# Moving the class token's variance, Newton and normalise steps later in the head-mixing loop, and the first two value projections earlier

A Trainium2 kernel in raw Bass, reviewed for correctness before it was run.

## The reference

~~~python
import numpy as np
import jax
import jax.numpy as jnp
def _softmax(x, axis=-1):
    return jax.nn.softmax(x, axis=axis)
def _gelu(x):
    return jax.nn.gelu(x, approximate=True)
def _silu(x):
    return jax.nn.silu(x)
def _sigmoid(x):
    return jax.nn.sigmoid(x)
def _layernorm(x, axis=-1, eps=1e-05):
    m = jnp.mean(x, axis=axis, keepdims=True)
    v = jnp.var(x, axis=axis, keepdims=True)
    return (x - m) / jnp.sqrt(v + eps)
def _scatter_add(tgt, idx, src, axis=0):
    return tgt.at[idx].add(src)
def _segment_sum(src, seg, n):
    return jax.ops.segment_sum(src, seg, n)
kernel_name = 'mk_vit_tower_cls_d1_tok_img1024_r4_1208ae'
def setup_inputs(seed: int=0):
    np.random.seed(seed)
    _w = jnp.asarray
    def _rec_inputs():
        import jax
        import jax.numpy as jnp
        _rk = jax.random.key(seed)
        x = 7.22013e-05 + 1.00017 * jax.random.normal(jax.random.fold_in(_rk, 1), (8, 64, 256, 4), jnp.float32)
        cls_tok = 0.02 * jax.random.normal(jax.random.fold_in(_rk, 5), (1, 1, 256), jnp.float32)
        return (x, cls_tok)
    x, cls_tok = _rec_inputs()
    def _L0_tok_setup():
        import jax, jax.numpy as jnp
        import numpy as np
        B, F, L, H, D = (8, 64, 256, 4, 64)
        MODEL = H * F
        WIN = 128
        def _local_mask():
            m = np.ones((L, L), dtype=bool)
            m = np.tril(m, WIN - 1)
            m = np.triu(m, -(WIN - 1))
            return jnp.asarray(m)
        def _flatten(y):
            n = y.shape[0]
            return y.transpose(0, 2, 3, 1).reshape(n, L, -1)
        key = jax.random.key(seed)
        ks = jax.random.split(key, 12)
        s = lambda n: 1.0 / np.sqrt(n)
        xav = np.sqrt(6.0 / (L + L))
        return {'x': jax.random.normal(ks[0], (B, F, L, H), jnp.float32), 'Wq_w': jax.random.normal(ks[1], (D, F), jnp.float32) * s(F), 'Wq_b': jnp.zeros((D,), jnp.float32), 'Wk_w': jax.random.normal(ks[2], (D, F), jnp.float32) * s(F), 'Wk_b': jnp.zeros((D,), jnp.float32), 'Wv_w': jax.random.normal(ks[3], (D, F), jnp.float32) * s(F), 'Wv_b': jnp.zeros((D,), jnp.float32), 'w_bias': jax.random.uniform(ks[4], (L, L), jnp.float32, -xav, xav), 'out_w': jax.random.normal(ks[5], (H * D, MODEL), jnp.float32) * s(H * D), 'out_b': jnp.zeros((MODEL,), jnp.float32), 'ln_g': jnp.ones((MODEL,), jnp.float32), 'ln_b': jnp.zeros((MODEL,), jnp.float32), 'local_mask': _local_mask()}
    _L0_tok_all = _L0_tok_setup()
    _L0_tok_in = {k: v for k, v in _L0_tok_all.items() if k in ('Wq_w', 'Wq_b', 'Wk_w', 'Wk_b', 'Wv_w', 'Wv_b', 'w_bias', 'out_w', 'out_b', 'ln_g', 'ln_b', 'local_mask')}
    del _L0_tok_all
    def _L0_attn_setup():
        import jax, jax.numpy as jnp
        import numpy as np
        HEADS = 16
        DIM_HEAD = 64
        LN_EPS = 0.001
        key = jax.random.key(seed)
        ks = jax.random.split(key, 4)
        B, N, D = (8, 128, 256)
        inner = HEADS * DIM_HEAD
        return {'x': jax.random.normal(ks[0], (B, N, D), dtype=jnp.float32), 'w_qkv': jax.random.normal(ks[1], (D, 3 * inner), dtype=jnp.float32) * D ** (-0.5), 'reattn_w': jax.random.normal(ks[2], (HEADS, HEADS), dtype=jnp.float32), 'ln_gamma': jnp.ones((HEADS,), dtype=jnp.float32), 'ln_beta': jnp.zeros((HEADS,), dtype=jnp.float32), 'w_out': jax.random.normal(ks[3], (inner, D), dtype=jnp.float32) * inner ** (-0.5), 'b_out': jnp.zeros((D,), dtype=jnp.float32)}
    _L0_attn_all = _L0_attn_setup()
    _L0_attn_in = {k: v for k, v in _L0_attn_all.items() if k in ('w_qkv', 'reattn_w', 'ln_gamma', 'ln_beta', 'w_out', 'b_out')}
    del _L0_attn_all
    def _L0_ffn_setup():
        import jax, jax.numpy as jnp
        import numpy as np
        HIDDEN = 256
        INNER = 1024
        def _weight_quant(w):
            scale = 1.0 / jnp.clip(jnp.mean(jnp.abs(w)), 1e-05)
            wq = jnp.clip(jnp.round(w * scale), -1.0, 1.0) / scale
            return w + jax.lax.stop_gradient(wq - w)
        def _act_quant(x):
            scale = 127.0 / jnp.clip(jnp.max(jnp.abs(x), axis=-1, keepdims=True), 1e-05)
            xq = jnp.clip(jnp.round(x * scale), -128.0, 127.0) / scale
            return x + jax.lax.stop_gradient(xq - x)
        def _bitlinear(x, w):
            return jnp.einsum('bsi,oi->bso', _act_quant(x), _weight_quant(w))
        key = jax.random.key(seed)
        k0, k1, k2, k3 = jax.random.split(key, 4)
        x = jax.random.normal(k0, (4, 512, HIDDEN), dtype=jnp.float32)
        w_gate = jax.random.normal(k1, (INNER, HIDDEN), dtype=jnp.float32) / np.sqrt(HIDDEN)
        w_up = jax.random.normal(k2, (INNER, HIDDEN), dtype=jnp.float32) / np.sqrt(HIDDEN)
        w_down = jax.random.normal(k3, (HIDDEN, INNER), dtype=jnp.float32) / np.sqrt(INNER)
        return {'x': x, 'w_gate': w_gate, 'w_up': w_up, 'w_down': w_down}
    _L0_ffn_all = _L0_ffn_setup()
    _L0_ffn_in = {k: v for k, v in _L0_ffn_all.items() if k in ('w_gate', 'w_up', 'w_down')}
    del _L0_ffn_all
    return {'x': x, 'cls_tok': cls_tok, 'L0_tok_Wq_w': _L0_tok_in['Wq_w'], 'L0_tok_Wq_b': _L0_tok_in['Wq_b'], 'L0_tok_Wk_w': _L0_tok_in['Wk_w'], 'L0_tok_Wk_b': _L0_tok_in['Wk_b'], 'L0_tok_Wv_w': _L0_tok_in['Wv_w'], 'L0_tok_Wv_b': _L0_tok_in['Wv_b'], 'L0_tok_w_bias': _L0_tok_in['w_bias'], 'L0_tok_out_w': _L0_tok_in['out_w'], 'L0_tok_out_b': _L0_tok_in['out_b'], 'L0_tok_ln_g': _L0_tok_in['ln_g'], 'L0_tok_ln_b': _L0_tok_in['ln_b'], 'L0_tok_local_mask': _L0_tok_in['local_mask'], 'L0_attn_w_qkv': _L0_attn_in['w_qkv'], 'L0_attn_reattn_w': _L0_attn_in['reattn_w'], 'L0_attn_ln_gamma': _L0_attn_in['ln_gamma'], 'L0_attn_ln_beta': _L0_attn_in['ln_beta'], 'L0_attn_w_out': _L0_attn_in['w_out'], 'L0_attn_b_out': _L0_attn_in['b_out'], 'L0_ffn_w_gate': _L0_ffn_in['w_gate'], 'L0_ffn_w_up': _L0_ffn_in['w_up'], 'L0_ffn_w_down': _L0_ffn_in['w_down']}
def reference(x, cls_tok, L0_tok_Wq_w, L0_tok_Wq_b, L0_tok_Wk_w, L0_tok_Wk_b, L0_tok_Wv_w, L0_tok_Wv_b, L0_tok_w_bias, L0_tok_out_w, L0_tok_out_b, L0_tok_ln_g, L0_tok_ln_b, L0_tok_local_mask, L0_attn_w_qkv, L0_attn_reattn_w, L0_attn_ln_gamma, L0_attn_ln_beta, L0_attn_w_out, L0_attn_b_out, L0_ffn_w_gate, L0_ffn_w_up, L0_ffn_w_down):
    import jax
    import jax.numpy as jnp
    def _L0_tok_ref(x, Wq_w, Wq_b, Wk_w, Wk_b, Wv_w, Wv_b, w_bias, out_w, out_b, ln_g, ln_b, local_mask):
        import jax, jax.numpy as jnp
        import numpy as np
        B, F, L, H, D = (8, 64, 256, 4, 64)
        MODEL = H * F
        WIN = 128
        def _local_mask():
            m = np.ones((L, L), dtype=bool)
            m = np.tril(m, WIN - 1)
            m = np.triu(m, -(WIN - 1))
            return jnp.asarray(m)
        def _flatten(y):
            n = y.shape[0]
            return y.transpose(0, 2, 3, 1).reshape(n, L, -1)
        def proj(w, b):
            y = jnp.einsum('nclh,dc->ndlh', x, w) + b[None, :, None, None]
            return _flatten(y)
        q = proj(Wq_w, Wq_b)
        k = proj(Wk_w, Wk_b)
        v = proj(Wv_w, Wv_b)
        wb = w_bias * local_mask.astype(w_bias.dtype)
        ew = jnp.exp(wb)
        ek = jnp.exp(k)
        num = jnp.einsum('ts,nsd->ntd', ew, ek * v)
        den = jnp.einsum('ts,nsd->ntd', ew, ek)
        y = jax.nn.sigmoid(q) * num / den
        h = y @ out_w + out_b + _flatten(x)
        mu = jnp.mean(h, axis=-1, keepdims=True)
        var = jnp.mean(jnp.square(h - mu), axis=-1, keepdims=True)
        return (h - mu) * jax.lax.rsqrt(var + 1e-05) * ln_g + ln_b
    def _L0_attn_ref(x, w_qkv, reattn_w, ln_gamma, ln_beta, w_out, b_out):
        import jax, jax.numpy as jnp
        import numpy as np
        HEADS = 16
        DIM_HEAD = 64
        LN_EPS = 0.001
        B, N, D = x.shape
        H, dh = (HEADS, DIM_HEAD)
        scale = dh ** (-0.5)
        qkv = x @ w_qkv
        q, k, v = jnp.split(qkv, 3, axis=-1)
        to_heads = lambda t: t.reshape(B, N, H, dh).transpose(0, 2, 1, 3)
        q, k, v = (to_heads(q), to_heads(k), to_heads(v))
        dots = jnp.einsum('bhid,bhjd->bhij', q, k) * scale
        attn = jax.nn.softmax(dots, axis=-1)
        attn = jnp.einsum('bhij,hg->bgij', attn, reattn_w)
        mean = jnp.mean(attn, axis=1, keepdims=True)
        var = jnp.var(attn, axis=1, keepdims=True)
        attn = (attn - mean) * jax.lax.rsqrt(var + LN_EPS)
        attn = attn * ln_gamma[None, :, None, None] + ln_beta[None, :, None, None]
        out = jnp.einsum('bhij,bhjd->bhid', attn, v)
        out = out.transpose(0, 2, 1, 3).reshape(B, N, H * dh)
        return out @ w_out + b_out
    def _L0_ffn_ref(x, w_gate, w_up, w_down):
        import jax, jax.numpy as jnp
        import numpy as np
        HIDDEN = 256
        INNER = 1024
        def _weight_quant(w):
            scale = 1.0 / jnp.clip(jnp.mean(jnp.abs(w)), 1e-05)
            wq = jnp.clip(jnp.round(w * scale), -1.0, 1.0) / scale
            return w + jax.lax.stop_gradient(wq - w)
        def _act_quant(x):
            scale = 127.0 / jnp.clip(jnp.max(jnp.abs(x), axis=-1, keepdims=True), 1e-05)
            xq = jnp.clip(jnp.round(x * scale), -128.0, 127.0) / scale
            return x + jax.lax.stop_gradient(xq - x)
        def _bitlinear(x, w):
            return jnp.einsum('bsi,oi->bso', _act_quant(x), _weight_quant(w))
        gate = jax.nn.silu(_bitlinear(x, w_gate))
        up = _bitlinear(x, w_up)
        return _bitlinear(gate * up, w_down)
    h = _L0_tok_ref(x, L0_tok_Wq_w, L0_tok_Wq_b, L0_tok_Wk_w, L0_tok_Wk_b, L0_tok_Wv_w, L0_tok_Wv_b, L0_tok_w_bias, L0_tok_out_w, L0_tok_out_b, L0_tok_ln_g, L0_tok_ln_b, L0_tok_local_mask)
    h = jnp.concatenate([jnp.broadcast_to(cls_tok, (h.shape[0], 1, h.shape[2])), h], axis=1)
    h = h + _L0_attn_ref(_layernorm(h, axis=-1), L0_attn_w_qkv, L0_attn_reattn_w, L0_attn_ln_gamma, L0_attn_ln_beta, L0_attn_w_out, L0_attn_b_out)
    h = h + _L0_ffn_ref(_layernorm(h, axis=-1), L0_ffn_w_gate, L0_ffn_w_up, L0_ffn_w_down)
    return h
_drawn_inputs = setup_inputs
def setup_inputs(seed=0):
    import zlib
    import numpy as np
    out = dict(_drawn_inputs(seed))
    spreads = {'L0_tok_Wq_b': (0.0, 0.412),
     'L0_tok_Wk_b': (0.0, 0.8),
     'L0_tok_Wv_b': (0.0, 0.1),
     'L0_tok_out_b': (0.0, 0.1),
     'L0_tok_ln_g': (1.0, 0.2),
     'L0_tok_ln_b': (0.0, 0.1),
     'L0_attn_ln_gamma': (1.0, 0.2),
     'L0_attn_ln_beta': (0.0, 0.1),
     'L0_attn_b_out': (0.0, 0.8)}
    factors = {'L0_tok_w_bias': 8.0, 'L0_ffn_w_gate': 7.611, 'L0_ffn_w_up': 7.805, 'L0_ffn_w_down': 7.834}
    for name, (base, spread) in spreads.items():
        noise = np.random.default_rng([zlib.crc32(name.encode()), seed]).standard_normal(out[name].shape)
        drawn = base * np.exp(spread * noise) if base else spread * noise
        out[name] = jnp.asarray(drawn.astype(out[name].dtype))
    for name, factor in factors.items():
        out[name] = (out[name] * factor).astype(out[name].dtype)
    return out
~~~

## The kernel before

This version passed the check below.

Parts that the change does not touch are left out, as marked.

~~~python
from contextlib import ExitStack
import concourse.bass as bass
from concourse import mybir
F32 = mybir.dt.float32
BF16 = mybir.dt.bfloat16
U8 = mybir.dt.uint8
U32 = mybir.dt.uint32
ALU = mybir.AluOpType
ACT = mybir.ActivationFunctionType
AX = mybir.AxisListType.X
P = 128
B = 8
T = 256
TT = T // P
M = 256
MC = M // P
F = 64
H = 16
DH = 64
HP = H // 2
INNER = H * DH
QG = 8
IB = P // QG
GH = 4
NGRP = H // GH
AW = T + 2
CQ, ONE = P, P + 1
NMIX = TT * 2 * 2
NO = HP // 2
FI = 1024
FK = FI // P
SCALE = float(DH) ** -0.5
EPS_TOK = 1e-5
EPS_LN = 1e-5
EPS_RE = 1e-3
QMAX = 127.0
QEPS = 1e-5
ROUND = 1.5 * 2.0 ** 23
# ... lines 39 to 44 left out
class Stage:
# ... lines 46 to 49 left out
    def at(self, b, step):
        return b * self.n + self.order[step]
    def before(self, b, step):
        return b * self.n + self.order[step] - 1
def is_(b, n):
    return isinstance(b, int) and b == n
def build(nc, t):
    with ExitStack() as ctx:
        def sb(name, shape, dt=F32):
            return ctx.enter_context(nc.sbuf_tensor(name, shape, dt))
        def sem(name):
            return ctx.enter_context(nc.semaphore(name))
# ... lines 62 to 170 left out
        big = [ctx.enter_context(nc.psum_tensor(f"big{i}", [P, 1024], F32)) for i in range(3)]
        bank = [big[2][:, 0:512], big[2][:, 512:1024]]\
            + [ctx.enter_context(nc.psum_tensor(f"bank{i}", [P, 512], F32)) for i in (2, 3)]
        def mix_place(n):
            return big[(n + 2) % 3]
        def o_bank(it, g):
            return bank[(2, 3)[g % 2] if it == 0 else g % 2]
        bank3_bf = bank[3][:, :].bitcast(BF16)
        big0_bf = big[0][:, :].bitcast(BF16)
# ... lines 180 to 200 left out
            "mean", "meanc", "wsc", "qc", "kc", ("ukp", 0), ("uk", 0), ("ukp", 1), ("uk", 1), ("uqp", 0),
            ("uq", 0), ("uqp", 1), ("uq", 1), "scp", "scr", "scd", "scc", "vg", "vb", "vbt", "z", "one_col"])
        setup_act = stage("setup_act", ["ew"])
        setup_pe = stage("setup_pe", ["ct", "q", "k", "tot", "v", "z"])
        setup_pool = stage("setup_pool", ["crs"] + [(x, i) for i in range(3) for x in ("r", "w", "c")])
        pairs, grps, mixes = range(HP), range(NGRP), range(NMIX)
        pe_a = stage("pe_a", [("kv", 0), ("kv", 1), "q", "den", "num", "h", "xt"])
        act_a = stage("act_a", [("ek", 0), ("ek", 1), "tanh", "xt"])
        dve_a = stage("dve_a", [("kv", 0), ("kv", 1), "rd", "t", "y", "h1", ("st", 0), ("st", 1), ("ag", 0),
                                ("ag", 1), "ve", ("n", 0), ("n", 1), ("st2", 0), ("st2", 1), ("ag2", 0),
                                ("ag2", 1), "ve2", ("n2", 0), ("n2", 1)])
        pool_a = stage("pool_a", ["res", ("ekv", 0), ("ekv", 1), "rs", "g", "b", "rs2"])
        pool_h = stage("pool_h", ["hold"])
        pool_x = stage("pool_x", ["xnv"])
        pool_r = stage("pool_r", [x for n in mixes for x in [(y, n) for y in ("x", "yy", "w")]
                                  + (["qx", "qyy", "qw", "cyy", "cw"] if n == 2 else [])])
        pe_s = stage("pe_s", [("qk", 0), "class", ("s", 0), ("qk", 1)]
                     + [x for p in pairs[1:] for x in ([("qk", p + 1)] if p < HP - 1 else []) + [("s", p)]] + ["pt"])
        act_s = stage("act_s", [("q", 0)] + [x for p in pairs for x in
                      ([("q", p + 1)] if p < HP - 1 else []) + [("e", p)] + ([("eck", p // 2)] if p % 2 else [])
                      ] + ["eq"])
        finish = ["tot", "r", "pck", ("p", 0)]
        dve_s = stage("dve_s", ["sck", "sq", "mq", "nq"]
                      + [x for p in pairs for x in
                         [("mx", p), ("nb", p)]
                         + ([("d", p // 2)] if p % 2 else [])
                         + ([(f, p // 2 - 1) for f in finish] if p and p % 2 == 0 else [])
                         + ([(("p", 1), p // 2 - 1)] if p > 2 and p % 2 else [])]
                      + [(f, NGRP - 1) for f in finish + [("p", 1)]] + ["rq", "pq", "pckt"])
        pool_s = stage("pool_s", ["pcc"])
        r_order, sq_order, a_order = [], [("sq", 0), ("ln", 0), ("ex", 0), "qs", "cs", ("sq", 1)], [("v", 0)]
        for n in mixes:
            r_order += [("r", n)] + {2: ["ca"], 3: ["cv"]}.get(n, [])
            if n:
                sq_order += ([("sq", n + 1)] if n < NMIX - 1 else []) + [("ln", n), ("ex", n)]\
                    + (["cx", "cln", "cex", "qln", "qex"] if n == 2 else [])
            a_order += ([("v", n + 1)] if 0 < n < NMIX - 1 else [])\
                + {4: ["qn3", "cn3", "qa", "ca"]}.get(n, [])\
                + [("n3", n), ("a", n)] + {0: [("v", 1)], 1: ["qv"]}.get(n, [])
        pe_r, act_r, dve_r = stage("pe_r", r_order), stage("act_r", sq_order), stage("dve_r", a_order)
        o_steps = [("o", it, g) for it in range(TT) for g in range(NO)]
        pe_o = stage("pe_o", o_steps[:NO] + [("out", 0)] + o_steps[NO:] + [("out", 1)])
        act_o = stage("act_o", [x for g in range(NO) for x in (("ob", g), ("o", 0, g))] + o_steps[NO:])
        dve_o = stage("dve_o", [("h3", 0), ("h3", 1)])
        pool_o = stage("pool_o", ["oc", "ac"])
        pe_v = stage("pe_v", [(tt, hf) for tt in range(TT) for hf in range(2)])
        act_v = stage("act_v", [(tt, hf) for tt in range(TT) for hf in range(2)])
        ff = ffn_stages("f", TT)
        fc = ffn_stages("fc", 1)
        pe_c = stage("pe_c", ["out"])
        dve_c = stage("dve_c", ["h3"])
        mask_words = hq[:, 0:TT * T // 2].bitcast(U32)
        mask_raw = hq[:, 0:TT * T // 2].bitcast(U8).rearrange("p (c l) -> p c l", c=TT)
# ... lines 254 to 262 left out
        SETUP_MIXER = [
# ... lines 264 to 269 left out
        SETUP_SP = [
# ... lines 271 to 273 left out
        SETUP_ACT = [
# ... lines 275 to 277 left out
        SETUP_FFN = [(raw[i], t[n]) for i, n in enumerate(("gate_t", "up_t", "down_t"))]
# ... lines 279 to 281 left out
        def _(sp):
# ... lines 283 to 289 left out
            def regroup(b):
                for g in grps:
                    if g == 0:
                        if is_(b, 0):
                            sp.wait_ge(setup_pe.sem, setup_pe.at(0, "z"))
                        else:
                            sp.wait_ge(pe_r.sem, pe_r.at(b - 1, ("r", NMIX - 1)))
                    for j in range(GH):
# ... lines 298 to 301 left out
            def store(b):
                for tt in range(TT):
                    sp.wait_ge(ff["dve"].sem, ff["dve"].at(b, ("o", tt)))
                    sp.dma_start(out_d[b, 1 + tt * P:1 + (tt + 1) * P, :], h3[:, tt, :]).then_inc(s_out, 16)
            def iteration(b, do_scores, do_mixer):
                if do_scores:
                    regroup(b + 1)
# ... lines 309 to 332 left out
        def _(pe):
# ... lines 334 to 370 left out
            def mixer_turn(b):
                for tt in range(TT):
                    pe.wait_ge(dve_a.sem, dve_a.at(b, ("n2", tt)))
                    if tt == 0 and not is_(b, 0):
                        pe.wait_ge(dve_r.sem, dve_r.at(b - 1, "ca"))
                    for c in range(MC):
                        last = nc.tensor.transpose(bank[2][:, c * T + tt * P:c * T + (tt + 1) * P],
                                                   xn[:, tt, c * P:(c + 1) * P], ident[:])
                last.then_inc(pe_a.sem, 1)
            def scores(b, first_project=None):
# ... lines 381 to 395 left out
                def qk(p):
                    if p >= 2:
                        pe.wait_ge(act_s.sem, act_s.at(b, ("q", p - 2)))
                    elif p == 1:
                        if not is_(b, 0):
                            pe.wait_ge(dve_o.sem, dve_o.at(b - 1, ("h3", 0)))
                    elif not is_(b, 0):
                        pe.wait_ge(dve_r.sem, dve_r.at(b - 1, ("a", NMIX - 2)))
                    for two in range(2):
# ... lines 405 to 409 left out
                def dots(p):
                    pe.wait_ge(act_s.sem, act_s.at(b, ("q", p)))
                    if p >= 2:
                        pe.wait_ge(act_s.sem, act_s.at(b, ("e", p - 2)))
                    elif p == 1:
                        pe.wait_ge(dve_s.sem, dve_s.at(b, "sq"))
                    elif not is_(b, 0):
                        pe.wait_ge(dve_r.sem, dve_r.at(b - 1, ("a", NMIX - 1)))
                    for j in range(2):
# ... lines 419 to 437 left out
                    last = nc.tensor.transpose(bank[2][0:H, it * P:(it + 1) * P], pck[:, it, :], ident[:])
                last.then_inc(pe_s.sem, 1)
            def mix_class(b):
                pe.wait_ge(dve_s.sem, dve_s.at(b, "pckt"))
                pe.wait_ge(pool_s.sem, pool_s.at(b, "pcc"))
                if not is_(b, 0):
                    pe.wait_ge(dve_o.sem, dve_o.at(b - 1, ("h3", 1)))
                if not is_(b, B - 1):
                    pe.wait_ge(dve_a.sem, dve_a.at(b + 1, "h1"))
                for jt in range(TT):
                    mm(bank[2][:, jt * H:(jt + 1) * H], pq[:, jt * P:(jt + 1) * P], w_mix16[:],
                       start=True, stop=True)
                mm(bank[2][0:H, 64:64 + T + 1], w_mix16[:], pckt[:], start=True, stop=True).then_inc(pe_r.sem, 1)
            def class_variance(b):
                pe.wait_ge(act_r.sem, act_r.at(b, "cs"))
                if not is_(b, 0):
                    pe.wait_ge(ff["dve"].sem, ff["dve"].at(b - 1, ("o", 1)))
                else:
                    pe.wait_ge(act_v.sem, act_v.at(b, (0, 0)))
                mm(bank[3][:, 0:T + 1], ones[0:H, :], s257, start=True, stop=True).then_inc(pe_r.sem, 1)
            def mix_heads(b, n):
                it, jt, hf = group(n)
                if n >= 3:
                    pe.wait_ge(dve_r.sem, dve_r.at(b, ("a", n - 3)))
                elif n and not is_(b, 0):
                    pe.wait_ge(ff["dve"].sem, ff["dve"].at(b - 1, (("t", "hh")[n - 1], 1)))
                elif n == 0:
                    for s in s_sh:
                        pe.wait_ge(s, 16 * GH * (NGRP // 2) * (b + 1))
                    pe.wait_ge(act_s.sem, act_s.at(b, ("e", HP - 1)))
                    if not is_(b, B - 1):
                        pe.wait_ge(dve_a.sem, dve_a.at(b + 1, "y"))
                    else:
                        pe.wait_ge(act_o.sem, act_o.at(b - 1, ("o", 1, NO - 1)))
                for i in range(IB // 2):
                    last = mm(mix_place(n)[:, i * P:(i + 1) * P],
                              pg[:, hf * (IB // 2) + i, it * T + jt * P:it * T + (jt + 1) * P], w_mix[:],
                              start=True, stop=True)
                last.then_inc(pe_r.sem, 1)
            def values(b, tt, hf):
                if (tt, hf) == (0, 0):
                    pe.wait_ge(pool_x.sem, pool_x.at(b, "xnv"))
                    if not is_(b, 0):
                        pe.wait_ge(ff["dve"].sem, ff["dve"].at(b - 1, ("o", 0)))
                elif (tt, hf) == (0, 1):
                    pe.wait_ge(act_r.sem, act_r.at(b, "cln"))
                else:
                    before = (tt, 0) if hf else (tt - 1, 1)
                    pe.wait_ge(act_v.sem, act_v.at(b, before))
                for c in range(MC):
                    last = mm(bank[3][:, :], xnv[:, c, tt * P:(tt + 1) * P],
                              w_qkv[:, c, 2 * INNER + hf * 512:2 * INNER + (hf + 1) * 512],
                              start=(c == 0), stop=(c == MC - 1))
                last.then_inc(pe_v.sem, 1)
            def attend(b, it, g):
                cols = slice(0, P + 2) if it == 0 else mixed(it)
                n = cols.stop - cols.start
                if g == 0:
                    pe.wait_ge(dve_r.sem, dve_r.at(b, ("a", NMIX // 2 * (it + 1) - 1)))
                    if it == 0:
                        if is_(b, 0):
                            pe.wait_ge(setup_dve.sem, setup_dve.at(0, "one_col"))
                        pe.wait_ge(act_v.sem, act_v.at(b, (1, 1)))
                        if not is_(b, B - 1):
                            pe.wait_ge(act_a.sem, act_a.at(b + 1, "xt"))
                    elif not is_(b, B - 1) and not is_(b, B - 2):
                        pe.wait_ge(dve_a.sem, dve_a.at(b + 2, ("kv", 1)))
                if g >= 2:
# ... lines 506 to 514 left out
            def project(b, it):
                pe.wait_ge(act_o.sem, act_o.at(b, ("o", it, NO - 1)))
                if it == 1 and not is_(b, B - 1):
                    pe.wait_ge(dve_s.sem, dve_s.at(b + 1, "pckt"))
                    if not is_(b, B - 2):
# ... lines 520 to 524 left out
            def ffn(b, st, rows, tiles):
                def turn_x(tt):
                    if tt:
                        pe.wait_ge(st["dve"].sem, st["dve"].at(b, ("hh", tt - 1)))
                    elif st is fc:
                        pe.wait_ge(ff["dve"].sem, ff["dve"].at(B - 1, ("hh", 1)))
                    elif not is_(b, B - 1):
                        pe.wait_ge(act_s.sem, act_s.at(b + 1, ("e", HP - 2)))
                    pe.wait_ge(st["dve"].sem, st["dve"].at(b, ("q2", tt)))
# ... lines 534 to 537 left out
                def gate_up(tt):
                    pe.wait_ge(st["act"].sem, st["act"].at(b, ("xt", tt)))
                    if st is ff and tt == 0 and is_(b, 0):
                        pe.wait_ge(setup_pool.sem, setup_pool.at(0, ("c", 2)))
                    for k, w in enumerate((w_gate, w_up)):
                        if k and st is ff and tt == 0 and not is_(b, B - 1):
                            pe.wait_ge(act_s.sem, act_s.at(b + 1, ("e", HP - 1)))
                        for hf in range(2):
                            for c in range(MC):
                                last = mm(big[k][0:rows, hf * 512:(hf + 1) * 512], xqt[:, c, tt * P:tt * P + rows],
                                          w[:, c, hf * 512:(hf + 1) * 512], start=(c == 0), stop=(c == MC - 1))
                        last.then_inc(st["pe"].sem, 1)
                def turn_h(tt):
                    pe.wait_ge(st["dve"].sem, st["dve"].at(b, ("r2", tt)))
                    if tt and not is_(b, B - 1):
                        pe.wait_ge(act_v.sem, act_v.at(b + 1, (0, 0)))
                    elif tt:
                        pe.wait_ge(st["dve"].sem, st["dve"].at(b, ("o", tt - 1)))
                    elif st is fc:
                        pe.wait_ge(ff["dve"].sem, ff["dve"].at(B - 1, ("o", 1)))
                    for k in range(FK):
# ... lines 559 to 573 left out
            def setup_class_qk():
                pe.wait_ge(s_w, 16 * len(SETUP_SP))
                pe.wait_ge(setup_dve.sem, setup_dve.at(0, "ct"))
                for which in range(2):
                    for hf in range(2):
                        for c in range(MC):
                            last = mm(big[which][:, hf * 512:(hf + 1) * 512], cls_t[:, c, 0:P],
                                      w_qkv[:, c, which * INNER + hf * 512:which * INNER + (hf + 1) * 512],
                                      start=(c == 0), stop=(c == MC - 1))
                    last.then_inc(setup_pe.sem, 1)
# ... lines 584 to 586 left out
            def setup_class_value():
                pe.wait_ge(setup_dve.sem, setup_dve.at(0, "mean"))
                for p in pairs:
                    for c in range(MC):
                        last = mm(bank[3][:, p:p + 1], w_qkv[:, c, 2 * INNER + p * P:2 * INNER + (p + 1) * P],
                                  cls_t[:, c, 0:1], start=(c == 0), stop=(c == MC - 1))
                last.then_inc(setup_pe.sem, 1)
                pe.wait_ge(setup_dve.sem, setup_dve.at(0, "vbt"))
                for p in pairs:
                    mm(bank[3][0:H + 1, 0:M], vbt[:, p, :], w_out[:, p, :], start=(p == 0), stop=False)
                mm(bank[3][0:H + 1, 0:M], last_row, b_out_row, start=False, stop=True).then_inc(setup_pe.sem, 1)
            def begin_mixing(b):
                mix_heads(b, 0)
                mix_heads(b, 1)
                mix_heads(b, 2)
                mix_class(b)
                values(b, 0, 0)
            def iteration(b, do_scores, do_mixer):
                mix_heads(b, 3)
                if not is_(b, 0):
                    ffn(b - 1, ff, P, TT)[-1](1)
                class_variance(b)
                mix_heads(b, 4)
                values(b, 0, 1)
                mix_heads(b, 5)
                values(b, 1, 0)
                mix_heads(b, 6)
                values(b, 1, 1)
                if do_scores:
                    mixer_turn(b + 1)
                mix_heads(b, 7)
                attend(b, 0, 0)
                attend(b, 0, 1)
                attend(b, 0, 2)
                attend(b, 0, 3)
                if do_scores:
                    scores(b + 1, lambda: project(b, 0))
                else:
                    project(b, 0)
                turn_x, gate_up, turn_h, down = ffn(b, ff, P, TT)
                turn_x(0)
                gate_up(0)
                if do_scores:
                    turn_class(b + 1)
                if do_mixer:
# ... lines 632 to 643 left out
                gate_up(1)
                if do_scores:
                    begin_mixing(b + 1)
                turn_h(1)
                if not do_scores:
                    down(1)
            pe.wait_ge(s_w1, 16 * len(SETUP_MIXER))
# ... lines 651 to 681 left out
        def _(act):
            A = nc.scalar.activation
# ... lines 684 to 701 left out
            def scores(b, before_last=None):
# ... lines 703 to 708 left out
                for p in pairs:
                    g = p // 2
                    if p < HP - 1:
                        q(p + 1)
                    elif before_last:
                        before_last()
                    act.wait_ge(dve_s.sem, dve_s.at(b, ("nb", p)))
                    if p % 2 == 0 and not (is_(b, 0) and g < 2):
                        act.wait_ge(s_sh[g % 2], 16 * GH * (b * 2 + g // 2))
                    for j in range(2):
# ... lines 719 to 729 left out
                if not is_(b, 0):
                    act.wait_ge(pe_r.sem, pe_r.at(b - 1, "ca"))
                A(pq[:], sqc[:], ACT.Exp, bias=nq[:, 0:1], scale=SCALE, accum_out=sumq[:, 0:1]).then_inc(act_s.sem, 1)
            def square(b, n):
                if n == 0:
                    nc.scalar.preload_act_table_set("natural_log_exp_and_others")
                act.wait_ge(pe_r.sem, pe_r.at(b, ("r", n)))
                if n < 2 and not is_(b, 0):
                    act.wait_ge(ff["dve"].sem, ff["dve"].at(b - 1, ("r2", n)))
                A(sqb[:, n % 2, :], mix_place(n)[:, :], ACT.Square, scale=0.5).then_inc(act_r.sem, 1)
            def root(b, n):
                act.wait_ge(dve_r.sem, dve_r.at(b, ("v", n)))
                if n == 0 and is_(b, 0):
                    act.wait_ge(setup_pool.sem, setup_pool.at(0, ("r", 2)))
                A(y0[:, n % 2, :], var[:, n % 2, :], ACT.Ln, bias=eps_re[:, 0:1]).then_inc(act_r.sem, 1)
                act.wait_ge(act_r.sem, act_r.at(b, ("ln", n)))
                A(y0[:, n % 2, :], y0[:, n % 2, :], ACT.Exp, scale=-0.5).then_inc(act_r.sem, 1)
            def begin_mixing(b):
                square(b, 0)
                root(b, 0)
                act.wait_ge(pe_r.sem, pe_r.at(b, "ca"))
                A(s32[:], bank[2][:, 0:TT * H].rearrange("p (t g) -> p t g", t=TT), ACT.Square, scale=0.5)\
                    .then_inc(act_r.sem, 1)
                A(s257, bank[2][0:H, 64:64 + T + 1], ACT.Square, scale=0.5).then_inc(act_r.sem, 1)
                values(b, 0, 0)
                square(b, 1)
            def mix(b, do_scores):
                for n in mixes[1:]:
                    if n < NMIX - 1:
                        square(b, n + 1)
                    root(b, n)
                    if n == 2:
                        act.wait_ge(pe_r.sem, pe_r.at(b, "cv"))
                        A(cvar, bank[3][0:H, 0:T + 1], ACT.Identity, bias=eps_re[0:H, 0:1]).then_inc(act_r.sem, 1)
                        A(cln, bank[3][0:H, 0:T + 1], ACT.Ln, bias=eps_re[0:H, 0:1]).then_inc(act_r.sem, 1)
                        act.wait_ge(act_r.sem, act_r.at(b, "cln"))
                        A(cln, cln, ACT.Exp, scale=-0.5).then_inc(act_r.sem, 1)
                        act.wait_ge(dve_r.sem, dve_r.at(b, "qv"))
                        A(qln[:], qvar[:], ACT.Ln, bias=eps_re[:, 0:1]).then_inc(act_r.sem, 1)
                        act.wait_ge(act_r.sem, act_r.at(b, "qln"))
                        A(qy0[:], qln[:], ACT.Exp, scale=-0.5).then_inc(act_r.sem, 1)
                    elif n == 3:
                        values(b, 0, 1)
                    elif n == 4:
                        values(b, 1, 0)
                    elif n == 5:
                        values(b, 1, 1)
                        if do_scores:
                            mixer_turned(b + 1)
                    elif n == 6:
                        attend(b, 0, 0)
                for g in range(1, NO):
                    attend(b, 0, g)
            def attend(b, it, g):
                act.wait_ge(pe_o.sem, pe_o.at(b, ("o", it, g)))
                if g == 0 and not is_(b, 0):
                    act.wait_ge(pool_o.sem, pool_o.at(b - 1, "oc"))
                    act.wait_ge(pe_o.sem, pe_o.at(b - 1, ("out", it)))
                if it == 0:
# ... lines 789 to 793 left out
                    act.wait_ge(act_o.sem, act_o.at(b, ("ob", g)))
                dst = slice(0, P + 1) if it == 0 else in_ot(it)
                n = dst.stop - dst.start
                for q in range(2):
# ... lines 798 to 800 left out
                last.then_inc(act_o.sem, 1)
            def values(b, tt, hf):
                if (tt, hf) == (0, 0) and not is_(b, 0):
                    act.wait_ge(pe_o.sem, pe_o.at(b - 1, ("o", 1, NO - 1)))
                act.wait_ge(pe_v.sem, pe_v.at(b, (tt, hf)))
                A(v[:, tt, hf * 512:(hf + 1) * 512], bank[3][:, :], ACT.Copy).then_inc(act_v.sem, 1)
            def ffn_x(b, st, rows, tt):
                act.wait_ge(st["pe"].sem, st["pe"].at(b, ("xt", tt)))
# ... lines 809 to 816 left out
            def ffn_h(b, st, rows, tt):
# ... lines 818 to 820 left out
                A(hqt[:, :, 0:rows], bank3_bf[:, 0:FK * P].rearrange("p (k l) -> p k l", k=FK)[:, :, 0:rows],
                  ACT.Copy).then_inc(st["act"].sem, 1)
            def iteration(b, do_scores, do_mixer):
                mix(b, do_scores)
                if do_scores:
                    scores(b + 1, lambda: ffn_x(b, ff, P, 0))
                else:
                    ffn_x(b, ff, P, 0)
                ffn_tanh(b, ff, P, 0)
# ... lines 830 to 863 left out
        def _(dve):
            V = nc.vector
# ... lines 866 to 916 left out
            def mixer_stats(b):
                dve.wait_ge(pool_a.sem, pool_a.at(b, "b"))
                norm_stats(b, dve_a, h2, P, range(TT), st_a, mv_a, ve_a, ("st2", "ag2", "ve2"))
            def mixer_norm(b):
                norm_apply(b, dve_a, h2, xn, P, range(TT), mv_a, rs_a, pool_a, "rs2")
            def scores(b, first=None, between={}):
# ... lines 923 to 952 left out
                for p in pairs:
# ... lines 954 to 960 left out
                    if p % 2:
# ... lines 962 to 965 left out
                        if p > 2:
                            normalise(p // 2 - 1, 1)
                    elif p:
                        finish_group(p // 2 - 1)
                    if p in between:
# ... lines 971 to 984 left out
            def mix(b, do_scores):
                def class_parts():
                    dve.wait_ge(pool_r.sem, pool_r.at(b, "cw"))
                    V.scalar_tensor_tensor(out=qrs[:], in0=qw[:], scalar=-3.0, in1=qy0[:], op0=ALU.add, op1=ALU.mult)\
                        .then_inc(dve_r.sem, 1)
                    V.scalar_tensor_tensor(out=cw, in0=cw, scalar=-3.0, in1=cln, op0=ALU.add, op1=ALU.mult)\
                        .then_inc(dve_r.sem, 1)
                    dve.wait_ge(dve_r.sem, dve_r.at(b, "cn3"))
                    if not is_(b, 0):
                        dve.wait_ge(pool_o.sem, pool_o.at(b - 1, "ac"))
                    V.tensor_tensor(an[:, :, :, CQ], bank[2][:, 0:TT * H].rearrange("p (t g) -> p t g", t=TT),
                                    qrs[:].unsqueeze(2).to_broadcast([P, TT, H]), ALU.mult).then_inc(dve_r.sem, 1)
                    V.tensor_tensor(ack[0:H, :], bank[2][0:H, 64:64 + T + 1], cw, ALU.mult).then_inc(dve_r.sem, 1)
                for n in mixes:
                    it, jt, hf = group(n)
                    if 0 < n < NMIX - 1:
                        variance(b, n + 1)
                    if n == 1:
                        if not is_(b, 0):
                            ffn_out(b - 1, ff, P, 1)
                    elif n == 4:
                        class_parts()
                    dve.wait_ge(pool_r.sem, pool_r.at(b, ("w", n)))
                    V.scalar_tensor_tensor(out=rstd[:, n % 2, :], in0=nww[:, n % 2, :], scalar=-3.0, in1=y0[:, n % 2, :],
                                           op0=ALU.add, op1=ALU.mult).then_inc(dve_r.sem, 1)
                    dve.wait_ge(dve_r.sem, dve_r.at(b, ("n3", n)))
                    if n == 0:
                        if not is_(b, 0):
                            dve.wait_ge(pe_o.sem, pe_o.at(b - 1, ("out", 1)))
                        else:
                            dve.wait_ge(setup_pool.sem, setup_pool.at(0, ("c", 2)))
                            V.memset(an[:, :, :, ONE], 1.0).then_inc(setup_dve.sem, 1)
                    dst = an[:, jt, :, mixed(it)].rearrange("p g (k i) -> p g k i", k=QG)
                    V.tensor_tensor(dst[:, :, :, hf * 8:(hf + 1) * 8],
                                    mix_place(n)[:, :].rearrange("p (i g k) -> p g k i", g=H, k=QG),
                                    rstd[:, n % 2, :].rearrange("p (i k) -> p k i", k=QG).unsqueeze(1)
                                    .to_broadcast([P, H, QG, 8]), ALU.mult).then_inc(dve_r.sem, 1)
                    if n == 0:
                        variance(b, 1)
                    elif n == 1:
                        dve.wait_ge(act_r.sem, act_r.at(b, "qs"))
                        V.reduce_sum(qvar[:], s32[:], AX).then_inc(dve_r.sem, 1)
                    elif n == 2 and do_scores:
                        mixer_stats(b + 1)
                    elif n == 4 and do_scores:
                        mixer_norm(b + 1)
            def project(b, it):
                dve.wait_ge(pe_o.sem, pe_o.at(b, ("out", it)))
# ... lines 1033 to 1036 left out
                V.tensor_tensor(h3[:, it, :], bank[2][:, it * M:(it + 1) * M], hold[:, it, :], ALU.add)\
                    .then_inc(dve_o.sem, 1)
            def ffn_stats(b, st, rows, tt, before):
                dve.wait_ge(*before)
                norm_stats(b, st["dve"], h3, rows, [tt], st_f, mv_f, ve_f, ("st", "ag", "ve"))
            def ffn_norm(b, st, rows, tt):
                s, r, c = st["dve"], slice(0, rows), slice(tt, tt + 1)
                if st is ff and tt == 0 and not is_(b, B - 1):
                    dve.wait_ge(pe_a.sem, pe_a.at(b + 1, "xt"))
                norm_apply(b, s, h3, xf, rows, [tt], mv_f, rs_f, st["pool"], ("rs", tt))
# ... lines 1047 to 1052 left out
            def ffn_quant(b, st, rows, tt):
# ... lines 1054 to 1066 left out
                V.tensor_tensor(cgu[r, c], cg_half[r, c], cu[r, c], ALU.mult).then_inc(s.sem, 1)
            def ffn_x(b, st, rows, tt, before, after=None):
                ffn_stats(b, st, rows, tt, before)
                ffn_norm(b, st, rows, tt)
# ... lines 1071 to 1104 left out
            def ffn_out(b, st, rows, tt):
                s, r = st["dve"], slice(0, rows)
                dve.wait_ge(st["pe"].sem, st["pe"].at(b, ("dn", tt)))
                V.scalar_tensor_tensor(out=h3[r, tt, :], in0=bank[3][r, 0:M], scalar=cd[r, tt:tt + 1],
                                       in1=h3[r, tt, :], op0=ALU.mult, op1=ALU.add).then_inc(s.sem, 1)
            def iteration(b, do_scores, do_mixer):
                mix(b, do_scores)
                h3_0 = dve_o.sem, dve_o.at(b, ("h3", 0))
# ... lines 1113 to 1237 left out
        def _(pool):
            G = nc.gpsimd
# ... lines 1240 to 1258 left out
            def mixer_out(b):
# ... lines 1260 to 1264 left out
                G.tensor_tensor(h2[:], h2[:], tok_b[:].unsqueeze(1).to_broadcast([P, TT, M]), ALU.add)\
                    .then_inc(pool_a.sem, 1)
            def mixer_norm(b):
                power(b, pool_a, dve_a, ve_a, rs_a, P, slice(0, TT), "ve2")
            def copy_xn(b):
                pool.wait_ge(act_a.sem, act_a.at(b, "xt"))
                if not is_(b, 0):
                    pool.wait_ge(pe_v.sem, pe_v.at(b - 1, (TT - 1, 1)))
                else:
                    pool.wait_ge(setup_pe.sem, setup_pe.at(0, "v"))
                copy_after_wait(xnv[:], xnt[:]).then_inc(pool_x.sem, 1)
# ... lines 1276 to 1284 left out
            def newton_class(b):
                pool.wait_ge(dve_r.sem, dve_r.at(b, "qv"))
                G.tensor_tensor(qt[:], qvar[:], eps_re[:, 0:1].to_broadcast([P, TT]), ALU.add).then_inc(pool_r.sem, 1)
                pool.wait_ge(act_r.sem, act_r.at(b, "qex"))
                G.tensor_tensor(qw[:], qy0[:], qy0[:], ALU.mult).then_inc(pool_r.sem, 1)
                pool.wait_ge(pool_r.sem, pool_r.at(b, "qyy"))
                G.tensor_tensor(qw[:], qt[:], qw[:], ALU.mult).then_inc(pool_r.sem, 1)
                G.tensor_tensor(cw, cln, cln, ALU.mult).then_inc(pool_r.sem, 1)
                pool.wait_ge(pool_r.sem, pool_r.at(b, "cyy"))
                G.tensor_tensor(cw, cvar, cw, ALU.mult).then_inc(pool_r.sem, 1)
            def keep(b):
                pool.wait_ge(pool_a.sem, pool_a.at(b, "b"))
                if not is_(b, 0):
                    pool.wait_ge(dve_o.sem, dve_o.at(b - 1, ("h3", 1)))
                else:
                    pool.wait_ge(setup_pe.sem, setup_pe.at(0, "ct"))
                copy_after_wait(hold[:], h2[:]).then_inc(pool_h.sem, 1)
            def class_probability(b):
                pool.wait_ge(dve_s.sem, dve_s.at(b, "pq"))
                if not is_(b, 0):
                    pool.wait_ge(pe_r.sem, pe_r.at(b - 1, "ca"))
                copy_after_wait(pckt[:, T:T + 1], pq[:, T:T + 1]).then_inc(pool_s.sem, 1)
            def class_columns(b):
                pool.wait_ge(act_o.sem, act_o.at(b, ("o", 0, NO - 1)))
                pool.wait_ge(dve_r.sem, dve_r.at(b, "ca"))
                copy_after_wait(idle[:], neg_half[:])
                G.tensor_copy(otc[:, :, bass.ds(b, 1)], ot[:, :, CQ:CQ + 1]).then_inc(pool_o.sem, 1)
                G.tensor_copy(ackc[:, bass.ds(b, 1)], ack[:, T:T + 1]).then_inc(pool_o.sem, 1)
            def iteration(b, do_scores, do_mixer):
                for n in mixes:
                    newton(b, n)
                    if n == 2:
                        newton_class(b)
                    elif n == 3 and do_scores:
                        mixer_norm(b + 1)
                if do_scores:
                    copy_xn(b + 1)
                class_columns(b)
                power(b, ff["pool"], ff["dve"], ve_f, rs_f, P, slice(0, 1), ("ve", 0))
                if do_scores:
                    class_probability(b + 1)
                if do_mixer:
                    residual(b + 2)
                    mixer_values(b + 2)
                if do_scores:
                    keep(b + 1)
                power(b, ff["pool"], ff["dve"], ve_f, rs_f, P, slice(1, 2), ("ve", 1))
                if do_mixer:
                    mixer_out(b + 2)
            pool.wait_ge(setup_dve.sem, setup_dve.at(0, "cve"))
# ... lines 1335 to 1337 left out
            mixer_out(0)
            mixer_norm(0)
            keep(0)
            pool.wait_ge(setup_dve.sem, setup_dve.at(0, "wsc"))
# ... lines 1342 to 1360 left out
def kernel(**inputs):
# ... lines 1362 to 1376 left out
    arrays = {
# ... lines 1378 to 1382 left out
        "b_q_tok": np.tile(x["L0_tok_Wq_b"], 2).reshape(P, 1),
        "b_kv_tok": np.concatenate([np.tile(x["L0_tok_Wk_b"], 2), np.tile(x["L0_tok_Wv_b"], 2)]),
# ... lines 1385 to 1403 left out
    t = {k: nc.dram_tensor(f"in_{k}", a.shape, mybir.dt.from_np(a.dtype), kind="ExternalInput").ap()
         for k, a in arrays.items()}
    t["out"] = nc.dram_tensor("out", (B, T + 1, M), F32, kind="ExternalOutput").ap()
# ... lines 1407 to 1410 left out
~~~

## The change

The class token's side path (variance matmul, Ln/Exp, Newton step, normalise) moves one or two groups later in the eight-group mixing loop, so that it stays off the critical path at the start of an image. The value projections (0,0) and (0,1) move ahead of the class matmuls, so bank 3 goes to useful work sooner. The stage lists `r_order`, `sq_order`, `a_order` and `pool_r` are edited to match. The bank 3 waits are re-chained as `("o", 1)`, values (0,1), class variance, values (1,0), values (1,1).

~~~diff
--- before.py
+++ after.py
@@ -212,9 +212,9 @@
         pool_a = stage("pool_a", ["res", ("ekv", 0), ("ekv", 1), "rs", "g", "b", "rs2"])
         pool_h = stage("pool_h", ["hold"])
         pool_x = stage("pool_x", ["xnv"])
         pool_r = stage("pool_r", [x for n in mixes for x in [(y, n) for y in ("x", "yy", "w")]
-                                  + (["qx", "qyy", "qw", "cyy", "cw"] if n == 2 else [])])
+                                  + (["qx", "qyy", "qw", "cyy", "cw"] if n == 4 else [])])
         pe_s = stage("pe_s", [("qk", 0), "class", ("s", 0), ("qk", 1)]
                      + [x for p in pairs[1:] for x in ([("qk", p + 1)] if p < HP - 1 else []) + [("s", p)]] + ["pt"])
         act_s = stage("act_s", [("q", 0)] + [x for p in pairs for x in
                       ([("q", p + 1)] if p < HP - 1 else []) + [("e", p)] + ([("eck", p // 2)] if p % 2 else [])
@@ -229,14 +229,14 @@
                       + [(f, NGRP - 1) for f in finish + [("p", 1)]] + ["rq", "pq", "pckt"])
         pool_s = stage("pool_s", ["pcc"])
         r_order, sq_order, a_order = [], [("sq", 0), ("ln", 0), ("ex", 0), "qs", "cs", ("sq", 1)], [("v", 0)]
         for n in mixes:
-            r_order += [("r", n)] + {2: ["ca"], 3: ["cv"]}.get(n, [])
+            r_order += [("r", n)] + {2: ["ca"], 4: ["cv"]}.get(n, [])
             if n:
                 sq_order += ([("sq", n + 1)] if n < NMIX - 1 else []) + [("ln", n), ("ex", n)]\
-                    + (["cx", "cln", "cex", "qln", "qex"] if n == 2 else [])
+                    + (["cx", "cln", "cex", "qln", "qex"] if n == 3 else [])
             a_order += ([("v", n + 1)] if 0 < n < NMIX - 1 else [])\
-                + {4: ["qn3", "cn3", "qa", "ca"]}.get(n, [])\
+                + {5: ["qn3", "cn3", "qa", "ca"]}.get(n, [])\
                 + [("n3", n), ("a", n)] + {0: [("v", 1)], 1: ["qv"]}.get(n, [])
         pe_r, act_r, dve_r = stage("pe_r", r_order), stage("act_r", sq_order), stage("dve_r", a_order)
         o_steps = [("o", it, g) for it in range(TT) for g in range(NO)]
         pe_o = stage("pe_o", o_steps[:NO] + [("out", 0)] + o_steps[NO:] + [("out", 1)])
@@ -449,12 +449,9 @@
                        start=True, stop=True)
                 mm(bank[2][0:H, 64:64 + T + 1], w_mix16[:], pckt[:], start=True, stop=True).then_inc(pe_r.sem, 1)
             def class_variance(b):
                 pe.wait_ge(act_r.sem, act_r.at(b, "cs"))
-                if not is_(b, 0):
-                    pe.wait_ge(ff["dve"].sem, ff["dve"].at(b - 1, ("o", 1)))
-                else:
-                    pe.wait_ge(act_v.sem, act_v.at(b, (0, 0)))
+                pe.wait_ge(act_v.sem, act_v.at(b, (0, 1)))
                 mm(bank[3][:, 0:T + 1], ones[0:H, :], s257, start=True, stop=True).then_inc(pe_r.sem, 1)
             def mix_heads(b, n):
                 it, jt, hf = group(n)
                 if n >= 3:
@@ -479,12 +476,16 @@
                     pe.wait_ge(pool_x.sem, pool_x.at(b, "xnv"))
                     if not is_(b, 0):
                         pe.wait_ge(ff["dve"].sem, ff["dve"].at(b - 1, ("o", 0)))
                 elif (tt, hf) == (0, 1):
+                    if not is_(b, 0):
+                        pe.wait_ge(ff["dve"].sem, ff["dve"].at(b - 1, ("o", 1)))
+                    else:
+                        pe.wait_ge(act_v.sem, act_v.at(b, (0, 0)))
+                elif (tt, hf) == (1, 0):
                     pe.wait_ge(act_r.sem, act_r.at(b, "cln"))
                 else:
-                    before = (tt, 0) if hf else (tt - 1, 1)
-                    pe.wait_ge(act_v.sem, act_v.at(b, before))
+                    pe.wait_ge(act_v.sem, act_v.at(b, (1, 0)))
                 for c in range(MC):
                     last = mm(bank[3][:, :], xnv[:, c, tt * P:(tt + 1) * P],
                               w_qkv[:, c, 2 * INNER + hf * 512:2 * INNER + (hf + 1) * 512],
                               start=(c == 0), stop=(c == MC - 1))
@@ -598,17 +599,17 @@
             def begin_mixing(b):
                 mix_heads(b, 0)
                 mix_heads(b, 1)
                 mix_heads(b, 2)
+                values(b, 0, 0)
                 mix_class(b)
-                values(b, 0, 0)
             def iteration(b, do_scores, do_mixer):
                 mix_heads(b, 3)
                 if not is_(b, 0):
                     ffn(b - 1, ff, P, TT)[-1](1)
+                values(b, 0, 1)
+                mix_heads(b, 4)
                 class_variance(b)
-                mix_heads(b, 4)
-                values(b, 0, 1)
                 mix_heads(b, 5)
                 values(b, 1, 0)
                 mix_heads(b, 6)
                 values(b, 1, 1)
@@ -746,20 +747,22 @@
                 A(y0[:, n % 2, :], y0[:, n % 2, :], ACT.Exp, scale=-0.5).then_inc(act_r.sem, 1)
             def begin_mixing(b):
                 square(b, 0)
                 root(b, 0)
+                values(b, 0, 0)
                 act.wait_ge(pe_r.sem, pe_r.at(b, "ca"))
                 A(s32[:], bank[2][:, 0:TT * H].rearrange("p (t g) -> p t g", t=TT), ACT.Square, scale=0.5)\
                     .then_inc(act_r.sem, 1)
                 A(s257, bank[2][0:H, 64:64 + T + 1], ACT.Square, scale=0.5).then_inc(act_r.sem, 1)
-                values(b, 0, 0)
                 square(b, 1)
             def mix(b, do_scores):
                 for n in mixes[1:]:
                     if n < NMIX - 1:
                         square(b, n + 1)
                     root(b, n)
                     if n == 2:
+                        values(b, 0, 1)
+                    elif n == 3:
                         act.wait_ge(pe_r.sem, pe_r.at(b, "cv"))
                         A(cvar, bank[3][0:H, 0:T + 1], ACT.Identity, bias=eps_re[0:H, 0:1]).then_inc(act_r.sem, 1)
                         A(cln, bank[3][0:H, 0:T + 1], ACT.Ln, bias=eps_re[0:H, 0:1]).then_inc(act_r.sem, 1)
                         act.wait_ge(act_r.sem, act_r.at(b, "cln"))
@@ -767,10 +770,8 @@
                         act.wait_ge(dve_r.sem, dve_r.at(b, "qv"))
                         A(qln[:], qvar[:], ACT.Ln, bias=eps_re[:, 0:1]).then_inc(act_r.sem, 1)
                         act.wait_ge(act_r.sem, act_r.at(b, "qln"))
                         A(qy0[:], qln[:], ACT.Exp, scale=-0.5).then_inc(act_r.sem, 1)
-                    elif n == 3:
-                        values(b, 0, 1)
                     elif n == 4:
                         values(b, 1, 0)
                     elif n == 5:
                         values(b, 1, 1)
@@ -1001,9 +1002,9 @@
                         variance(b, n + 1)
                     if n == 1:
                         if not is_(b, 0):
                             ffn_out(b - 1, ff, P, 1)
-                    elif n == 4:
+                    elif n == 5:
                         class_parts()
                     dve.wait_ge(pool_r.sem, pool_r.at(b, ("w", n)))
                     V.scalar_tensor_tensor(out=rstd[:, n % 2, :], in0=nww[:, n % 2, :], scalar=-3.0, in1=y0[:, n % 2, :],
                                            op0=ALU.add, op1=ALU.mult).then_inc(dve_r.sem, 1)
@@ -1312,12 +1313,12 @@
                 G.tensor_copy(ackc[:, bass.ds(b, 1)], ack[:, T:T + 1]).then_inc(pool_o.sem, 1)
             def iteration(b, do_scores, do_mixer):
                 for n in mixes:
                     newton(b, n)
-                    if n == 2:
+                    if n == 3 and do_scores:
+                        mixer_norm(b + 1)
+                    elif n == 4:
                         newton_class(b)
-                    elif n == 3 and do_scores:
-                        mixer_norm(b + 1)
                 if do_scores:
                     copy_xn(b + 1)
                 class_columns(b)
                 power(b, ff["pool"], ff["dve"], ve_f, rs_f, P, slice(0, 1), ("ve", 0))
~~~

## The check

The check is the build for the chip, then a run in the instruction-level simulator with its race detector on. The run must end, and the outputs must be finite and agree with the reference within bounds. The ways it can end:

A. it passes
B. a data race: two accesses to the same memory (SBUF, PSUM or DRAM) that nothing orders, a PSUM bank conflict among them
C. a semaphore race: a wait that different increments can meet, or an increment or clear that is not ordered with a wait and can change what the wait sees
D. deadlock or hang: instructions wait on each other for ever, whether the build finds the cycle, the simulator stops, or the run times out
E. NaN or inf turns up in an output or on the way
F. wrong values: finite, but they differ from the reference by more than the check allows
G. a read of memory that was never written or still holds another tile's data, or an access out of bounds
H. the build refuses the kernel: no space, an operand or instruction that the hardware rules do not allow, or a check of the builder such as low-precision accumulation
I. the chip stops the program with an error

## The review, before the run

**Counts against program order.** Each stage list was compared with its engine's new code.
- PE issues r0 r1 r2 ca r3 r4 cv r5 r6 r7, which matches `{2: ["ca"], 4: ["cv"]}`.
- ACT issues sq0 ln0 ex0 qs cs sq1, and then cx..qex after ex3. This matches `n == 3`.
- DVE issues v6, qn3, cn3, qa, ca, n3(5), a5, which matches `{5: [...]}`.
- Pool issues the class five after w4, which matches `n == 4`.
- pe_v and act_v keep their order. No count is off.

**Bank 3.** The chain is closed.
- values(0,1) waits for `("o", 1)` of b-1, or for act_v (0,0) when b = 0.
- class_variance waits for act_v (0,1), values(1,0) waits for `cln`, and values(1,1) waits for act_v (1,0).
- attend waits for act_v (1,1).
- turn_h(1) still waits for act_v(b+1, (0,0)).

**Deadlock.** None was found.
- ACT at n=2 needs pe_v (0,1). PE reaches that after mix_heads(3) and down(1), with `("o", 1)` coming from DVE at n=1.
- `cv` needs only act_v (0,1) and `cs`.
- class_parts needs `cw`, which needs w4 and qex; both come earlier.
- mixer_turn(b+1) waits for `ca`, and class_parts needs nothing that PE issues after mixer_turn.

**Small class buffers.** By these names, s32, s257, cvar, cln, qw and cw are rewritten only after v3 or later of the next image, or after a semaphore that ACT already waited on. Any aliasing in the omitted allocations cannot be checked.

**Bank 2 and column CQ of `an`.** This place deserves the least trust. `mix_class` fills bank 2, columns 0:32 and 64:321. DVE reads them in `qa` and `ca`, and `qa` writes `an[:, :, :, CQ]`. The next two PE users are:
- `mixer_turn(b + 1)` writes bank 2 and waits for `dve_r.at(b - 1, "ca")`, which is this image's `ca`.
- `attend(b, 0, g)` writes bank 2 for even g through `bank[(2, 3)[g % 2]]`. It reads `an` over `slice(0, P + 2)`, so column CQ = 128 is included.

attend(b,0,0) itself waits only for `("a", NMIX // 2 * (it + 1) - 1)` = a3, for setup_dve `one_col` when b = 0, for act_v (1,1), and for act_a `xt` of b+1 unless b is B-1. None of these names `qa` or `ca`.

For b < B-1 the mixer_turn wait, earlier in PE program order, covers both. For b = B-1, `if do_scores: mixer_turn(b + 1)` does not run. What remains is mix_heads(b,7), which waits for `("a", n - 3)` = a4.

Before the change class_parts ran at n=4, so the order was v5, qn3, cn3, qa, ca, n3(4), a4. Waiting for a4 therefore implied `ca`. Now the order is a4, v6, qn3, cn3, qa, ca, n3(5), a5. The a4 wait is satisfied at least five DVE increments too early.

No other path closes the gap:
- act_v (1,1) follows root(5), which waits for v5, and square(6), which waits for r6. r6 needs only a3.
- ACT's first `o` copy follows root(6), which waits for v6, still before qa. So attend(7,0,2) is also uncovered.
- The first PE wait behind class_parts comes through root(7) and v7, and then act_o `("o", 0, 1)`. That reaches attend(7,0,3) and project, so `ack` is safe, but it is too late for g = 0 and 2 on bank 2 and for g = 0..2 on column CQ.

So on image 7, PE writes bank 2 while DVE may still be reading it, and PE reads `an`'s CQ column unordered against `qa`. The Trainium skill's page "PSUM — Partial Sum Buffer" describes two engines on one bank and quadrant at once as a collision error.

The gap is also likely to occur in time. After a4, PE has only mix_heads(7) left before attend, while DVE has variance(6) and the class operations. A `ca` wait in attend, or an a5 wait, would be needed.

**Shapes, dtypes and numerics.** These are untouched.

Chances: A 6%, B 86%, C 1%, D 3%, E 0.5%, F 2%, G 1%, H 0.3%, I 0.2%.

Forecast: B.

## The result

The version failed with a data race.

~~~text
PsumBankConflict: PSUM bank conflict (core 0): DVE READ(bank2) and the earlier PE WRITE(bank2) both use PSUM bank 6, partitions 0-31, and nothing orders them: the earlier instruction is PE instruction #2340 and engine DVE is only synchronized with PE instructions through #2324. Two engines may not access one 2048-byte PSUM bank within the same 32-partition quadrant at the same time, reads included and whether or not their bytes overlap (here partitions 0-63 on PE and 0-127 on DVE): the bank is one single-ported RAM per partition and the hardware does not arbitrate. On trn2 the NEFF runs to completion and NRT reports TRAINIUM_NC_ERROR_TYPE_PSUM_COLLISION (NRT_EXEC_COMPLETED_WITH_ERR, code 1004), a colliding read can return corrupted data and a colliding Activation or DVE write is mostly dropped; measured for every pairing of a PE write, an Activation read or write and a DVE read or write in one block, clean across quadrants and across banks. Order the two with a semaphore wait, or put them on different banks. (neuron-cc's scheduler fences such pairs, in a pass concourse does not run; Tile serializes the accesses to each PSUM bank.)
Prior Instruction I-1922 :  PE Matmult out=[dt.float32@bank2_set+256:[[512, 64], [1, 130]]] in=[dt.float32@an_set+4644:[[8256, 128], [1, 130]], dt.float32@v_set+1152:[[2048, 128], [1, 64]]] start_tensor_calc=False stop_tensor_calc=True tile_size=(128, 64) tile_position=(0, 0) 
Current Instruction I-4719 : DVE TensorTensor wait:S[pool_o]>=14 out=[dt.float32@an_set+128:[[8256, 128], [258, 32]]] in=[dt.float32@bank2_set:[[512, 128], [1, 32]], dt.float32@qrs_set:[[2, 128], [1, 2], [0, 16]]] op=AluOpType.mult  update:S[dve_r]++1
~~~

## The repair

A later version passed the same check. Against the failing version:

~~~diff
--- before.py
+++ after.py
@@ -488,19 +488,19 @@
                 for c in range(MC):
                     last = mm(bank[3][:, :], xnv[:, c, tt * P:(tt + 1) * P],
                               w_qkv[:, c, 2 * INNER + hf * 512:2 * INNER + (hf + 1) * 512],
                               start=(c == 0), stop=(c == MC - 1))
                 last.then_inc(pe_v.sem, 1)
             def attend(b, it, g):
                 cols = slice(0, P + 2) if it == 0 else mixed(it)
                 n = cols.stop - cols.start
                 if g == 0:
-                    pe.wait_ge(dve_r.sem, dve_r.at(b, ("a", NMIX // 2 * (it + 1) - 1)))
+                    pe.wait_ge(dve_r.sem, dve_r.at(b, "ca" if it == 0 else ("a", NMIX - 1)))
                     if it == 0:
                         if is_(b, 0):
                             pe.wait_ge(setup_dve.sem, setup_dve.at(0, "one_col"))
                         pe.wait_ge(act_v.sem, act_v.at(b, (1, 1)))
                         if not is_(b, B - 1):
                             pe.wait_ge(act_a.sem, act_a.at(b + 1, "xt"))
                     elif not is_(b, B - 1) and not is_(b, B - 2):
                         pe.wait_ge(dve_a.sem, dve_a.at(b + 2, ("kv", 1)))
                 if g >= 2:
~~~

## Why

The change moves `class_parts()` on DVE from `elif n == 4:` to `elif n == 5:`, and `a_order` follows with `{5: ["qn3", "cn3", "qa", "ca"]}`. The stage lists stay consistent. What breaks is an ordering that no line stated for the last image.

`qa` and `ca` read the class mixes in bank 2, and `qa` writes column `CQ` of `an`. `attend(b, 0, g)` uses both: for even g it writes `bank[2]`, and its `cols = slice(0, P + 2)` includes column 128, which is `CQ`. Its own wait on DVE is `("a", NMIX // 2 * (it + 1) - 1)`, which is a3 for `it == 0`. That precedes `qa` both before and after the change.

The missing order came from elsewhere. For b below B-1, `mixer_turn(b + 1)` precedes `attend` on PE and waits for `dve_r.at(b - 1, "ca")`, which is `ca` of the current image. For the last image that call is skipped. There only `mix_heads(b, 7)` remained, with its wait for `("a", n - 3)` = a4.

Before the change DVE's order was qn3, cn3, qa, ca, n3(4), a4, so a4 implied `ca`. After it the order is a4, v6, qn3, cn3, qa, ca. The same wait is now met five increments before `ca`.

The message fits this. The DVE instruction waits for `S[pool_o]>=14`. `pool_o` has two steps per image and the wait is `pool_o.at(b - 1, "ac")`, so 2·6 + 2 = 14 and b = 7, the last image. It reads 32 columns at the start of bank 2 and writes from `an_set+128` with step 258, so it is `qa`.

The PE instruction reads `an_set+4644` = 16·258 + 2·258, which is jt 1, head 2, over 130 columns. With four heads per step that is `attend(7, 0, 0)`.

DVE was ordered behind PE only through #2324, sixteen instructions before #2340. That gap equals two matmuls of `values(7, 1, 1)`, eight of `mix_heads(7, 7)` and six of `attend(7, 0, 0)`. So #2324 would be the last matmul of `mix_heads(7, 6)`. DVE reaches that one through ACT's `square(b, 6)`, if the omitted `variance` waits for that square. The order of matmuls inside `attend` is also omitted, so the count of six agrees with the message but is not read from a line.

The repair changes one wait: `"ca" if it == 0 else ("a", NMIX - 1)`. The `it == 1` case is unchanged, since NMIX // 2 · 2 − 1 is NMIX − 1. For `it == 0`, `ca` lies after a3 and after `qa` on the same counter. The new wait therefore keeps the old order and adds the missing one for bank 2 and for column `CQ`.

It is a cure, because PE now waits for the real last reader and writer. For b < 7 it restates what `mixer_turn` already gave. The bank 3 waits, the moved `values` calls and the other stage lists had no part in the fault. They stand unchanged in the version that passed.

The evidence does not settle whether the outputs of the failing version would also have been wrong, or whether the race on `CQ` would have been reported separately. No output comparison is shown for that version.

## On a chip

It could do harm on a chip. The Trainium skill's page "PSUM — Partial Sum Buffer" says that a TensorE write and a VectorE read in one bank and quadrant at once raise `PSUM_COLLISION`, end with status 1004 and can give the reader wrong data. Even without overlap in time, the code lets `attend` of image 7 overwrite the class mix and read `an`'s `CQ` column before `qa` has run; whether the timing does so on a chip is not run.

## The review in hindsight

The review was right in cause and letter. The deciding step was to list the PE users of bank 2 that follow `mix_class`, and to ask for each image which wait proves that `ca` is done. For b < B-1 it found `mixer_turn(b + 1)`, and for the last image it found only the a4 wait of `mix_heads(b,7)`.

It then wrote DVE's order before and after the move: "qn3, cn3, qa, ca, n3(4), a4" against "a4, v6, qn3, cn3, qa, ca". It then ruled out the other paths, through act_v (1,1), r6 and ACT's first `o` copy.

The tool named the predicted pair, a PE matmul that fits `attend(7, 0, 0)` and DVE's `qa`, in the predicted image. The review's proposed `ca` wait in attend is the repair that passed. No real flaw shows.

## What to carry to other kernels

When a step moves later in one engine's order, look for every wait on a neighbouring step that used to imply it: a wait for a4 covered `ca` only while `ca` stood in front of a4. Check the first and last trips separately, because a call guarded by `do_scores` may hold the only wait that orders a shared PSUM bank. Let each writer of a bank wait for the bank's last reader by name, since a wait that names the reader moves with it and a wait on a neighbour does not. After a reorder, check again which reader is last, on each engine that reads the bank.
